# A change to a kernel

A Trainium2 kernel in raw Bass. Each change is traced through the code before it is run; then its result is given, and at the end why.

## The inputs

From the reference program:

~~~python
kernel_name = 'mk_gnn_preln_d4_gnn_r8_bb0fb2'
~~~

The reference program's inputs, by name, type and shape:

~~~text
x: float32 [6250, 128]
src: int32 [100000]
dst: int32 [100000]
edge_attr_128: float32 [100000, 128]
L0_gnn_W: float32 [128, 128]
L0_gnn_att_src: float32 [128]
L0_gnn_att_dst: float32 [128]
L0_gnn_bias: float32 [128]
L1_gnn_Wq: float32 [4, 128, 128]
L1_gnn_Wk: float32 [4, 128, 128]
L1_gnn_gamma: float32 [512]
L1_gnn_beta: float32 [512]
L1_gnn_Wr: float32 [512, 128]
L1_gnn_br: float32 [512]
L1_gnn_Wo: float32 [128, 512]
L1_gnn_bo: float32 [128]
L2_gnn_W_node: float32 [128, 128]
L2_gnn_b_node: float32 [128]
L2_gnn_W_e1: float32 [128, 128]
L2_gnn_b_e1: float32 [128]
L2_gnn_W_e2: float32 [128, 128]
L2_gnn_b_e2: float32 [128]
L2_gnn_W_fc1: float32 [128, 128]
L2_gnn_b_fc1: float32 [128]
L2_gnn_W_fc2: float32 [128, 128]
L2_gnn_b_fc2: float32 [128]
L3_gnn_W1: float32 [128, 256]
L3_gnn_b1: float32 [256]
L3_gnn_W2: float32 [256, 128]
L3_gnn_b2: float32 [128]
~~~

## The kernel

This version passes the check below. Parts that the changes do not touch are left out, as marked.

~~~python
from contextlib import ExitStack
import numpy as np
import concourse.bass as bass
from concourse import mybir
P = 128
C = 8
RING = 4
RING0 = 24
OVER_HT = 6
SHARED = 8
RING1 = 10
RING2 = 8
ROUND, GATHERED = 7, 4
# ... lines 14 to 39 left out
ds = bass.ds
# ... lines 41 to 51 left out
    def __init__(self, eng, sem, before=0):
        self.eng, self.sem, self.before, self.n = eng, sem, before, 0
    def add(self, ins):
        ins.then_inc(self.sem, 1)
        self.n += 1
        return ins
# ... lines 58 to 193 left out
def norm_phase(nc, k, m, name, table=None, x_from=None, x_kept=None, early=None, measured=True, product=None):
# ... lines 195 to 198 left out
    with ExitStack() as ctx:
# ... lines 200 to 216 left out
        def wait_rows(eng, g):
            if g in by_vector:
                eng.wait_ge(h_vector, by_vector.index(g) + 1)
            else:
                eng.wait_ge(h_scalar, G4 * (by_scalar.index(g) + 1))
        with nc.Block() as block:
# ... lines 223 to 318 left out
            def _(sp):
# ... lines 320 to 324 left out
                if early is not None:
                    sp.dma_start(m.src_idx[:], k.dram["src_tl"]).then_inc(early.idx_loaded, 16)
# ... lines 327 to 617 left out
def steps(eng, k, w, count, body, ring=RING):
    full = count // ring
    with eng.Fori(0, full) as i:
        for j in range(ring):
            body(lambda d, i=i, j=j: At(k, w, i, j + d, ring))
    for j in range(count % ring):
        body(lambda d, j=j: At(k, w, full, j + d, ring))
# ... lines 625 to 628 left out
def skewed(eng, count, place, slots, period=4):
    full = max(0, (count - 4) // period)
    def ends(first, last):
        for i in range(first, last):
            for offset, body in slots:
                if 0 <= i + offset < count:
                    body(place(0, i + offset))
    ends(-2, 2)
    if full:
        with eng.Fori(0, full) as turn:
            for i in range(2, 2 + period):
                for offset, body in slots:
                    body(place(turn, i + offset))
    ends(2 + period * full, count + 2)
def woven(eng, count, place, slots_of, period, before=None):
    full = (count - 4) // period
    def position(turn, i):
# ... lines 646 to 648 left out
        for offset, body in slots_of(None if plain else j):
            if offset is None:
                body(group)
            elif not isinstance(turn, int) or 0 <= i + offset < count:
                body(place(turn, i + offset))
# ... lines 654 to 662 left out
def over_chunks(eng, k, wide, body, ring=RING):
    if not wide:
        steps(eng, k, None, k.NC, lambda at: body(at(0)), ring)
    else:
        with eng.Fori(0, k.NW) as w:
            steps(eng, k, w, k.NC, lambda at: body(at(0)))
# ... lines 669 to 703 left out
def clear_bank(pe, m, bank, count, span=CW):
    pe.matmul(bank[:, 0:count * span], m.zeros[:], m.zeros[:, 0:span].unsqueeze(1).to_broadcast([1, count, span]), start=True, stop=False)
PARTS = 4
def wait_rows(eng, landed, uses):
    for part in landed:
        eng.wait_ge(part, uses * (16 * C // len(landed)))
def gather_part(pool, rows, idx, landed, table, q):
    per = C // len(landed)
    for t in range(q * per, (q + 1) * per):
        pool.indirect_dma_start(rows[:, t, :], None, table, bass.IndirectOffsetOnAxis(ap=idx[:, t:t + 1], axis=0)
                                ).then_inc(landed[q], 16)
def gather_chunk(pool, rows, idx, landed, table):
    for q in range(len(landed)):
        gather_part(pool, rows, idx, landed, table, q)
def gather_paced(pool, rows, idx, landed, table, turn, seen, ahead=None):
    parts = len(landed)
    for q in range(parts):
# ... lines 721 to 726 left out
        gather_part(pool, rows, idx, landed, table, q)
def gather_behind(pool, rows, idx, landed, table, seen, marks):
    per = C // (len(marks) + 1)
    for q in range(len(marks) + 1):
# ... lines 731 to 734 left out
        for t in range(q * per, (q + 1) * per):
            pool.indirect_dma_start(rows[:, t, :], None, table, bass.IndirectOffsetOnAxis(ap=idx[:, t:t + 1], axis=0)
# ... lines 737 to 739 left out
def copy_indices(pool, m, turn, b, count, ready):
    pool.tensor_copy(m.idx[b][:, 0:count * C], m.src_idx[:, ds(turn * (RING * C), count * C)]).then_inc(ready, 1)
def early_semaphores(nc, name):
    early = Names()
    early.gathered = [[nc.alloc_semaphore(f"{name}gathered{r}_{q}") for q in range(PARTS)] for r in range(RING1)]
    early.idx_ready = nc.alloc_semaphore(name + "idx_ready")
    early.idx_seen = nc.alloc_semaphore(name + "idx_seen")
    early.all = sum(early.gathered, []) + [early.idx_ready, early.idx_seen]
    return early
def early_rows(nc, name, rows, begun):
    early = Names()
    early.rows, early.begun = rows, begun
    early.gathered = [[nc.alloc_semaphore(f"{name}gathered{r}")] for r in range(len(rows))]
    early.idx_loaded, early.dst_loaded = nc.alloc_semaphore(name + "idx_loaded"), nc.alloc_semaphore(name + "dst_loaded")
    early.hT_kept = nc.alloc_semaphore(name + "hT_kept")
    early.all = sum(early.gathered, []) + [early.idx_loaded, early.dst_loaded, early.hT_kept]
    return early
def gather_straight(pool, k, m, early, table, first, count):
    over_hT = (RING0 - OVER_HT - 2) * C
    for n in range(first, min(first + count, len(early.rows) * C)):
        if n == over_hT:
            pool.wait_ge(early.hT_kept, 64)
        pool.indirect_dma_start(early.rows[n // C][:, n % C, :], None, table,
                                bass.IndirectOffsetOnAxis(ap=m.src_idx[:, n:n + 1], axis=0)).then_inc(early.gathered[n // C][0], 16)
def first_turn(pool, k, m, early, table):
    copy_indices(pool, m, 0, 0, turn_size(k, 0), early.idx_ready)
    pool.wait_ge(early.idx_ready, 1)
    pool.sem_inc(early.idx_seen, 1)
    for r in range(turn_size(k, 0)):
        gather_paced(pool, m.rows[r], m.idx[0][:, r * C:(r + 1) * C], early.gathered[r], table, 0, early.idx_seen,
                     early.gathered[r - 1] if r else None)
def gather_windows_of_ring(pool, k, m, s, table):
    for landed in s.gathered[0:RING]:
        wait_rows(pool, landed, 1)
        pool.sem_inc(s.idx_seen, 1)
    def chunk_rows(at):
        idx = s.idx[0][:, at.r * C:(at.r + 1) * C]
        pool.wait_ge(s.agg_ready, at.n + 1)
        pool.sem_inc(s.idx_seen, 1)
        pool.tensor_copy(idx, m.src_idx[:, ds(at.chunk * C, C)]).then_inc(s.idx_ready, 1)
        pool.wait_ge(s.idx_ready, at.n + 1)
        pool.sem_inc(s.idx_seen, 1)
        gather_chunk(pool, s.rows[at.r], idx, s.gathered_w[at.r], table)
    over_chunks(pool, k, True, chunk_rows)
def gather_ring(pool, k, m, s, table, begun, marks):
# ... lines 785 to 787 left out
    def copy(turn, b, count):
        pool.tensor_copy(s.idx[b][:, 0:count * C], m.src_idx[:, ds(turn * (ring * C), count * C)]).then_inc(s.idx_ready, 1)
    def one_turn(turn, b, first, count, following):
        pool.wait_ge(s.idx_ready, turn + 1)
        pool.sem_inc(s.idx_seen, 1)
        for r in range(first, count):
            if first == 0:
                pool.wait_ge(s.agg_ready, turn * ring + (r + 1 + RING - ring))
                pool.sem_inc(s.idx_seen, 1)
            if r == count - 1 and following:
                copy(turn + 1, 1 - b, following)
            if first == 0:
                gather_behind(pool, s.rows[r], s.idx[b][:, r * C:(r + 1) * C], s.gathered[r], table, s.idx_seen, marks(turn * ring, r - ring))
            else:
                gather_paced(pool, s.rows[r], s.idx[b][:, r * C:(r + 1) * C], s.gathered[r], table, turn, s.idx_seen,
                             s.gathered[r - 1] if r else None)
# ... lines 804 to 811 left out
def gather_by_window(pool, k, m, s, table):
    if s.early is not None:
        for landed in s.early.gathered:
            wait_rows(pool, landed, 1)
            pool.sem_inc(s.idx_seen, 1)
    def chunk_rows(at):
        idx = m.idx[0][:, at.r * C:(at.r + 1) * C]
        pool.wait_ge(s.rows_free[at.r], at.turn + 1)
        pool.sem_inc(s.idx_seen, 1)
        pool.tensor_copy(idx, m.src_idx[:, ds(at.chunk * C, C)]).then_inc(s.idx_ready, 1)
        pool.wait_ge(s.idx_ready, at.n + 1)
        pool.sem_inc(s.idx_seen, 1)
        gather_chunk(pool, m.rows[at.r], idx, s.gathered_w[at.r], table)
    over_chunks(pool, k, True, chunk_rows)
def gather_in_order(pool, k, m, s, table):
    first = 0 if s.early is None else 1
    idx_ready = s.idx_ready if s.early is None else s.early.idx_ready
    turns = -(-k.NC // RING)
    def one_turn(turn, b, count, ahead):
        pool.wait_ge(idx_ready, turn + 1)
        pool.sem_inc(s.idx_seen, 1)
        for r in range(count):
            pool.wait_ge(s.rows_free[r], turn + 1)
            pool.sem_inc(s.idx_seen, 1)
            if r == count - 1 and ahead:
                copy_indices(pool, m, turn + 1, 1 - b, ahead, idx_ready)
            gather_paced(pool, m.rows[r], m.idx[b][:, r * C:(r + 1) * C], s.gathered[r], table, turn, s.idx_seen,
                         s.gathered[r - 1] if r else None)
    if first == 0:
        copy_indices(pool, m, 0, 0, turn_size(k, 0), idx_ready)
# ... lines 842 to 848 left out
def gather_long_ring(pool, k, m, s, table, marks):
# ... lines 850 to 852 left out
    def copy(turn, b, count):
        pool.tensor_copy(s.idx[b][:, 0:count * C], m.src_idx[:, ds(turn * (ring * C), count * C)]).then_inc(s.idx_ready, 1)
    def one_turn(turn, b, count, following):
        pool.wait_ge(s.idx_ready, turn)
        pool.sem_inc(s.idx_seen, 1)
        for r in range(count):
            pool.wait_ge(s.rows_free[r % shared], (turn - 1) * (ring // shared) + (r // shared + 2))
            pool.sem_inc(s.idx_seen, 1)
            if r == count - 1 and following:
                copy(turn + 1, 1 - b, following)
            gather_behind(pool, s.rows[r], s.idx[b][:, r * C:(r + 1) * C], s.gathered[r], table, s.idx_seen, marks(turn * ring, r - ring))
# ... lines 864 to 870 left out
def gather_freed(pool, k, m, s, table, marks):
# ... lines 872 to 874 left out
    def copy(turn, b, count):
        pool.tensor_copy(s.idx[b][:, 0:count * C], m.src_idx[:, ds(turn * (ring * C), count * C)]).then_inc(s.idx_ready, 1)
    def one_turn(turn, b, count, following, first=False):
        pool.wait_ge(s.idx_ready, turn + 1)
        pool.sem_inc(s.idx_seen, 1)
        for r in range(count):
            pool.wait_ge(s.rows_free[r], turn + 1)
            pool.sem_inc(s.idx_seen, 1)
            if r == count - 1 and following:
                copy(turn + 1, 1 - b, following)
            if first:
                gather_paced(pool, s.rows[r], s.idx[b][:, r * C:(r + 1) * C], s.gathered[r], table, turn, s.idx_seen,
                             s.gathered[r - 1] if r else None)
            else:
                gather_behind(pool, s.rows[r], s.idx[b][:, r * C:(r + 1) * C], s.gathered[r], table, s.idx_seen, marks(turn * ring, r - ring))
# ... lines 890 to 899 left out
def arrived(s, at):
    return (s.gathered if at.w is None else s.gathered_w)[at.r]
def edge_resources(nc, m, ctx, name, onehots=2, early=None, onehot_width=CW):
# ... lines 903 to 910 left out
    s.gathered = [[sem(f"gathered{b}_{q}") for q in range(PARTS)] for b in range(RING)] if early is None else early.gathered
    s.gathered_w = s.gathered if early is None else [[sem(f"gathered_w{b}")] for b in range(RING)]
    s.idx_ready, s.idx_seen = sem("idx_ready"), sem("idx_seen")
    s.agg_ready, s.agg_free, s.added = sem("agg_ready"), sem("agg_free"), sem("added")
# ... lines 915 to 920 left out
    at = s.onehot[b] if len(s.onehot) == 2 else s.onehot[0]
# ... lines 922 to 933 left out
def attention_edges(nc, k, m, acc, ad, early):
    STEPS = C + 7
    with ExitStack() as ctx:
# ... lines 937 to 949 left out
        s.idx = [sb(f"idx{b}", [P, len(s.rows) * C], I32) for b in range(2)]
        with nc.Block() as block:
# ... lines 952 to 967 left out
            def _(v):
# ... lines 969 to 973 left out
                def path(wide):
                    W = CW if wide else W_NARROW
                    weights = weights_of[wide]
                    if wide:
                        for landed in early.gathered:
# ... lines 979 to 1002 left out
                    def add(at):
                        S = span_of(wide)
                        cols = ds(chunk_window(v, k, m, at), S)
                        v.wait_ge(s.agg_ready, at.n + 1)
                        for n, (window, part) in enumerate(((acc[:, 0, cols], slice(0, P)), (acc[0:HALF, 1, cols], slice(0, HALF)),
                                                            (acc[HALF:P, 1, cols], slice(HALF, P)))):
                            v.tensor_tensor(window, window, agg[at.b][part, n * S:(n + 1) * S], ALU.add).then_inc(s.added, 1)
                        v.wait_ge(s.added, 3 * at.n + 3)
                        v.sem_inc(s.agg_free, 1)
                        v.sem_inc(s.rows_free[at.r], 1)
# ... lines 1013 to 1038 left out
class Round:
    def __init__(self, number, half, static):
        self.n, self.b, self.half, self.static = number, number % 2 if static else None, half, static
def rounds_of(k):
    count = k.NC // ROUND
    return count, k.NC - count * ROUND
def over_rounds(eng, k, body):
    count, rest = rounds_of(k)
    assert count > LEAD + 2 and rest <= GATHERED and LEAD % 2 == 0
    loops = (count - 1 - LEAD) // 2
    for n in range(LEAD):
        body(Round(n, n // 2, True))
    with eng.Fori(0, loops) as i:
        for b in range(2):
            at = Round(i * 2 + (LEAD + b), i + LEAD // 2, False)
            at.b = b
            body(at)
    for n in range(LEAD + 2 * loops, count):
        body(Round(n, n // 2, True))
def plan_counts(v, k, m, planned, tile_first, tile_last, plan, fit):
    T = rounds_of(k)[0] * ROUND * C
# ... lines 1060 to 1069 left out
    at = tile_first.bitcast(F32)
# ... lines 1071 to 1086 left out
    ch.step(v.tensor_scalar(whole_no, m.src_idx[:], P - 1, None, ALU.bitwise_and))
    ch.step(v.tensor_copy(m.low[:], whole_no))
    ch.step(v.tensor_scalar(whole_no, m.src_idx[:], 7, None, ALU.logical_shift_right))
# ... lines 1090 to 1097 left out
def mixed_sum_edges(nc, k, m, name, table, x_to):
    NB = -(-k.N // P)
    rows_of = table[0:NB * P, :]
    GATHER = GATHERED
    L = (ROUND - GATHER) * C
# ... lines 1103 to 1107 left out
    rounds, rest = rounds_of(k)
    shares = [NB * 3 * n // (L - 1) for n in range(L)]
    LAG = LEAD - 1
    woven_count = rounds - LAG
    NORM = G4 + 7
    whole_by = lambda n: max(ROUND * (n - 1) + GATHER - 1, ROUND * (n - 1) + GATHER if SHARES // 2 * SHARE >= C else 0)
    assert all(PER_GROUP * (n - LAG + 1) <= whole_by(n) for n in range(LAG, rounds))
    assert GATHER % 2 == 0 and rest == 0 and woven_count <= woven_groups(k)
    assert max(banks[n + 1] - banks[n] for n in range(SHARE)) * SHARE_COLS <= 512
    with ExitStack() as ctx:
# ... lines 1118 to 1123 left out
        more = [sb(f"rows{n}", [P, C, P], F32) for n in range(2 * GATHER - RING)]
# ... lines 1125 to 1142 left out
        idx = [sb(f"idx{b}", [P, GATHER * C], I32) for b in range(2)]
# ... lines 1144 to 1150 left out
        s.gathered = [[sem(f"gathered{b}_{q}") for q in range(PARTS)] for b in range(len(slots))]
        s.gathered_w = s.gathered
        s.idx_ready, s.idx_seen = sem("idx_ready"), sem("idx_seen")
        s.agg_ready, s.agg_free, s.added = sem("agg_ready"), sem("agg_free"), sem("added")
# ... lines 1155 to 1167 left out
        late_y = lambda g: (agg[1], out_ps[rounds % 2])[g % 2]
        with nc.Block() as block:
            @block.sync
            def _(sp):
                groups = lambda of, g: of.rearrange("(n p) d -> p n d", p=P)[:, g * G4:(g + 1) * G4, :]
                for i, g in enumerate(pair):
                    sp.dma_start(x_of[i][:], groups(k.dram["x_dram"], g)).then_inc(x_loaded[i], 16)
                for t, d in ((w1, k.dram["W1"]), (w2, k.dram["W2"]), (b1, k.dram["b1"]), (bias, k.dram["b2"].partition_broadcast(P))):
                    sp.dma_start(t[:], d).then_inc(weights_loaded, 16)
                for i, g in enumerate(pair):
                    sp.wait_ge(h_ready, G4 * i + blocks_of(g))
                    sp.dma_start(groups(table, g)[:, 0:blocks_of(g), :], node_h[i].rearrange("p (b d) -> p b d", d=P)[:, 0:blocks_of(g), :]
                                 ).then_inc(table_stored, 16)
                for i, g in enumerate(pair):
                    sp.wait_ge(node_added, i + 1)
                    sp.dma_start(groups(k.dram["x_dram"], g), x_of[i][:]).then_inc(x_stored, 16)
                sp.wait_ge(x_stored, 32)
                for g in range(2):
                    sp.dma_start(x_of[g][:], groups(k.dram["x_dram"], g)).then_inc(x_loaded[g], 16)
                for g in range(k.NG):
                    sp.wait_ge(y_added, g + 2)
                    sp.dma_start(groups(x_to, g), x_of[g % 2][:]).then_inc(x_kept, 16)
                    if g + 2 < k.NG:
                        sp.wait_ge(x_kept, 16 * (g + 1))
                        sp.dma_start(x_of[g % 2][:], groups(k.dram["x_dram"], g + 2)).then_inc(x_loaded[g % 2], 16)
                sp.wait_ge(x_kept, 16 * k.NG)
                sp.wait_ge(weights_loaded, 64)
                sp.wait_ge(table_stored, 32)
            @block.gpsimd
            def _(pool):
                pool.iota(number_i, [[1, COLS]], base=0, channel_multiplier=0).then_inc(number_ready, 1)
                pool.wait_ge(table_stored, 32)
                def gather_round(at):
                    for j in range(GATHER):
                        r = GATHER * at.b + j
                        ahead = s.gathered[r - 1] if j else None
                        pool.wait_ge(s.rows_free[r], at.half + 1)
                        pool.sem_inc(s.idx_seen, 1)
                        if at.static and at.n < 2:
                            first = (at.n * ROUND + j) * C
                            gather_paced(pool, slots[r], m.src_idx[:, first:first + C], s.gathered[r], rows_of, at.half, s.idx_seen, ahead)
                        else:
                            if j == 0:
                                pool.wait_ge(s.idx_ready, at.n - 1)
                                pool.sem_inc(s.idx_seen, 1)
# ... lines 1213 to 1232 stand in the diff
                def relu(g, half, z):
                    act.wait_ge(z_ready, 2 * g + (half + 1))
                    if half == 0:
                        act.wait_ge(y_ready, g + 1)
                    act.activation(mid[:, half, 0:z.shape[1]], z, ACT.Relu, bias=b1[:, half:half + 1]).then_inc(mid_ready, 1)
                def node_lows():
                    for n, (func, scale, bias) in enumerate(((ACT.Abs, 1.0, 0.0), (ACT.Exp, -1.0, 0.0), (ACT.Ln, 1.0, 1.0))):
                        for i, g in enumerate(pair):
                            cols = slice(0, blocks_of(g) * P)
                            if n == 0:
                                act.wait_ge(node_z_ready, i + 1)
                            else:
                                act.wait_ge(node_low_ready, 2 * (n - 1) + i + 1)
                            act.activation(node_low[i][:, cols], (node_low if n else node_z)[i][:, cols], func, bias=bias, scale=scale).then_inc(node_low_ready, 1)
                def node_rows():
                    for i, g in enumerate(pair):
                        act.wait_ge(norm_chain, (i + 1) * NORM)
                        act.activation(node_rstd[:, i, :], node_mv[:, i, :, 1], ACT.Ln, bias=m.eps[:]).then_inc(log_ready, 1)
                        act.wait_ge(log_ready, i + 1)
                        act.activation(node_rstd[:, i, :], node_rstd[:, i, :], ACT.Exp, scale=-0.5).then_inc(rstd_ready, 1)
                    for i, g in enumerate(pair):
                        act.wait_ge(node_shift_ready, i + 1)
                        for b in range(blocks_of(g)):
                            act.activation(node_h[i][:, b * P:(b + 1) * P], x_of[i][:, b, :], ACT.Relu,
                                           bias=node_shift[:, i, b:b + 1], scale=node_rstd[:, i, b:b + 1]).then_inc(h_ready, 1)
                def narrow():
                    def keep(n, b, t):
                        share, bank = t // SHARE, t % SHARE
                        blocks = slice(banks[bank], banks[bank + 1])
                        place = count_ps[bank][:, 0:(banks[bank + 1] - banks[bank]) * SHARE_COLS]
                        act.wait_ge(counted, n * L + (t + 1 + SHARE))
                        act.activation(counts[b][:, blocks, share * SHARE_COLS:(share + 1) * SHARE_COLS],
                                       place.rearrange("p (n w) -> p n w", w=SHARE_COLS), ACT.Copy).then_inc(count_free, 1)
                    def body(at):
                        if at.static and at.n == 0:
                            act.wait_ge(parted, 10)
                            act.wait_ge(product_ready, 6)
                            act.wait_ge(table_stored, 32)
                        else:
                            act.wait_ge(products, at.n)
                        for t in range(L):
                            if not (at.static and at.n == rounds - 1):
                                keep(at.n + 1, 1 - at.b, t)
                            if t in (13, 16) and not (at.static and at.n < LAG):
                                relu(at.n - LAG, t // 16, agg[1][:])
# ... lines 1278 to 1282 left out
                    over_rounds(act, k, body)
# ... lines 1284 to 1295 left out
            def _(v):
# ... lines 1297 to 1365 left out
                def wide_path():
                    def make(at):
                        onehot_of(v, m, s, at.chunk, at.w, at.b)[1].then_inc(onehot_ready, 1)
                    def add(at):
                        window = acc[:, ds(chunk_window(v, k, m, at), CW)]
                        v.wait_ge(s.agg_ready, at.n + 1)
                        v.tensor_tensor(window, window, agg[at.b][:, 0:CW], ALU.add).then_inc(s.added, 1)
                        v.wait_ge(s.added, at.n + 1)
                        v.sem_inc(s.agg_free, 1)
                        v.sem_inc(s.rows_free[at.r], 1)
                    v.sem_inc(s.agg_free, 2)
                    for step in (node_take, node_bias, node_middle, node_to_x, node_shifts, node_turned):
                        step()
                    v.wait_ge(product_taken, 6)
                    v.wait_ge(weights_loaded, 64)
                    over_chunks_lagged(v, k, True, make, add, lambda w: next_window(v, m, windows, w))
                    late_groups(0, k.NG)
                def narrow():
                    def hots(n, t, first=False):
                        tile = n * (ROUND * C) + (GATHER * C + t)
                        if t % SHARE == 0 and not (first and t == 0):
                            v.wait_ge(counted, n * L + t)
                        q = t % HOTS
                        if t % SHARE == 0:
                            v.tensor_tensor(low_hot[q // SHARE][:], number_b[:].unsqueeze(1).to_broadcast([P, SHARE, P]),
                                            m.low[:, ds(tile, SHARE)].unsqueeze(2).to_broadcast([P, SHARE, P]), ALU.is_equal).then_inc(hot_ready, 1)
                        v.tensor_scalar(key_hot[q][:], number[:, 0:NB * SHARE_WIDTH[q % SHARE]], m.key[:, ds(tile, 1)], None,
                                        ALU.is_equal).then_inc(hot_ready, 1)
                    def make(n, j):
                        chunk = n * ROUND + j
                        v.tensor_tensor(place_hot[j % 2][:].rearrange("p (t w) -> p t w", w=W_NARROW),
                                        m.iota_f[:, 0:W_NARROW].unsqueeze(1).to_broadcast([P, C, W_NARROW]),
                                        m.place_f[:, ds(chunk * C, C)].unsqueeze(2).to_broadcast([P, C, W_NARROW]),
                                        ALU.is_equal).then_inc(placed_ready, 1)
                    def add(n, b, j):
                        g = n * GATHER + j
                        base = v.value_load(m.base_i[0:1, ds((n * ROUND + j) * C, 1)], min_val=0, max_val=k.N - 1)
                        window = acc[:, ds(base, SPAN)]
                        v.wait_ge(s.agg_ready, g + 1)
                        v.tensor_tensor(window, window, agg[0][:, 0:SPAN], ALU.add).then_inc(s.added, 1)
                        v.wait_ge(s.added, g + 1)
                        v.sem_inc(s.agg_free, 1)
                        v.sem_inc(s.rows_free[GATHER * b + j], 1)
                    def windows_of(n, b, half):
                        v.wait_ge(products, n + 1)
                        for i in range(half * SHARES // 2, (half + 1) * SHARES // 2):
                            base = v.value_load(m.base_i[0:1, ds((n * ROUND + GATHER) * C + i * SHARE, 1)], min_val=0, max_val=k.N - 1)
# ... lines 1413 to 1418 stand in the diff
                        for t in range(L):
                            if t == 1 and not second:
                                add(n - 1, 1 - b, 2)
                            if t == 2:
                                make(n, 0)
                            if t == 5 and not (at.static and n < LEAD):
# ... lines 1425 to 1430 stand in the diff
                                windows_of(n - 1, 1 - b, 0 if t == 10 else 1)
                            if t == 12:
                                add(n, b, 0)
                            if t == 13:
                                make(n, 2)
                            if t == 20:
                                add(n, b, 1)
                            if t == 21:
                                make(n, 3)
                            if not (at.static and n == rounds - 1):
                                hots(n + 1, t)
                    v.sem_inc(window_added, 2 * SHARES)
                    v.sem_inc(s.agg_free, 1)
                    node_take()
                    node_bias()
                    for t in range(L):
                        hots(0, t, True)
                        if t == 0:
                            node_middle()
                        if t == SHARE - 1:
                            node_to_x()
                            node_shifts()
                        if t == 7:
                            node_turned()
                        if t == 9:
                            node_parts()
                    v.wait_ge(product_taken, 6)
                    v.wait_ge(weights_loaded, 64)
                    over_rounds(v, k, body)
                    b = rounds % 2
# ... lines 1461 to 1469 stand in the diff
            def _(pe):
                def node_first():
                    for i, g in enumerate(pair):
                        count = blocks_of(g) * P
                        pe.matmul(out_ps[i][:, 0:count], wf1[:], acc[:, g * GN:g * GN + count], start=True, stop=True).then_inc(product_ready, 1)
                def node_second():
                    for i, g in enumerate(pair):
                        pe.wait_ge(product_taken, i + 1)
                        pe.wait_ge(node_mid_ready, i + 1)
                        for b in range(blocks_of(g)):
                            cols = slice(b * P, (b + 1) * P)
                            ins = pe.matmul(out_ps[i][:, cols], node_mid[i][:, cols], wf2[:], start=True, stop=True)
                        ins.then_inc(product_ready, 1)
                def node_turn():
                    for i, g in enumerate(pair):
                        pe.wait_ge(product_taken, 2 + i + 1)
                        pe.wait_ge(h_ready, G4 * i + blocks_of(g))
                        for b in range(blocks_of(g)):
                            cols = slice(b * P, (b + 1) * P)
                            ins = pe.transpose(out_ps[i][:, cols], node_h[i][:, cols], m.ident[:])
                        ins.then_inc(product_ready, 1)
                def z_product(g, half, z):
                    pe.matmul(z, w1[:, half * P:(half + 1) * P], acc[:, ds(g * GN, z.shape[1])], start=True, stop=True).then_inc(z_ready, 1)
                def y_product(g, y, count=G4):
                    pe.wait_ge(mid_ready, 2 * g + 2)
                    for q in range(count):
                        cols = slice(q * P, (q + 1) * P)
                        for half in range(2):
                            ins = pe.matmul(y[:, cols], mid[:, half, cols], w2[:, half, :], start=(half == 0), stop=(half == 1))
                    ins.then_inc(y_ready, 1)
                def late_group(g, between=lambda: None):
                    if g >= 2:
                        pe.wait_ge(mid_ready, 2 * g - 2)
                    pe.wait_ge(y_added, g)
                    for half in range(2):
                        z_product(g, half, late_z(g, half))
                    between()
                    y_product(g, late_y(g), blocks_of(g))
                def wide_path():
                    node_first()
# ... lines 1510 to 1522 left out
                    pe.wait_ge(s.added, k.NW * k.NC)
# ... lines 1524 to 1526 left out
                def narrow():
                    def sums(n, half, b, j):
                        g, r, bank = n * GATHER + j, GATHER * b + j, agg[0]
                        rel = bases_of(pe, nc, k, m.rel_i, n * ROUND + j, None, SPAN - W_NARROW)
                        pe.wait_ge(s.agg_free, g + 1)
                        clear_bank(pe, m, bank, 1, SPAN)
                        wait_rows(pe, s.gathered[r], half + 1)
# ... lines 1534 to 1558 left out
                    def begin(n, b):
                        pe.wait_ge(count_free, n * L + (L + SHARE))
                        pe.wait_ge(window_added, n * SHARES + SHARES)
                    def body(at):
                        n, b = at.n, at.b
                        start_up = at.static and n == 0
                        if start_up:
                            pe.wait_ge(parted, 10)
                            pe.wait_ge(product_taken, 6)
                        for t in range(L):
                            if not (at.static and n == rounds - 1):
                                build(n + 1, t)
                            if t == 0 and not start_up:
                                sums(n - 1, at.half - 1 + b, 1 - b, GATHER - 1)
                            if t == 1:
                                begin(n, b)
                            if t >= 1:
                                multiply(n, b, shares[t - 1], shares[t])
                            if t in (6, 12, 18):
                                sums(n, at.half, b, t // 6 - 1)
                            if t in (13, 16, 20) and not (at.static and n < LAG):
                                g = n - LAG
                                if t == 13:
                                    pe.wait_ge(window_added, n * SHARES + (SHARES + SHARES // 2))
                                    pe.wait_ge(y_added, g + 1)
                                    z_product(g, 0, agg[1][:])
                                if t == 16:
                                    pe.wait_ge(mid_ready, 2 * g + 1)
                                    z_product(g, 1, agg[1][:])
                                if t == 20:
                                    y_product(g, agg[1])
                    pe.sem_inc(counted, SHARE)
                    pe.sem_inc(count_free, SHARE)
                    node_first()
                    node_second()
                    for t in range(L):
                        build(0, t)
                        if t == SHARE - 1:
                            node_turn()
                    pe.wait_ge(weights_loaded, 64)
                    over_rounds(pe, k, body)
                    sums(rounds - 1, (rounds - 1) // 2, (rounds - 1) % 2, GATHER - 1)
                    pe.wait_ge(window_added, (rounds + 2) * SHARES)
                    for g in range(woven_count, k.NG):
                        late_group(g)
                pe.sem_inc(y_ready, 1)
                both_paths(pe, m, lambda wide: wide_path() if wide else narrow(), m.fits_i)
def split_rows(v, parted, before, rows, left, parts):
    ch = Chain(v, parted, before)
    ch.step(v.tensor_copy(parts[0], rows))
    ch.step(v.tensor_tensor(left, rows, parts[0], ALU.subtract))
    ch.step(v.tensor_copy(parts[1], left))
    ch.step(v.tensor_tensor(left, left, parts[1], ALU.subtract))
    ch.step(v.tensor_copy(parts[2], left))
def filter_edges(nc, k, m, acc, table):
    E = C * P
    SETUP = 15
    with ExitStack() as ctx:
        s, sb, sem = edge_resources(nc, m, ctx, "e2_")
        more = [sb(f"rows{r}", [P, C, P], F32) for r in range(RING2 - RING)]
        s.rows = m.rows + [rows[:] for rows in more]
        s.rows_free += [sem(f"rows_free{r}") for r in range(RING, RING2)]
        s.gathered += [[sem(f"gathered{r}_{q}") for q in range(PARTS)] for r in range(RING, RING2)]
        s.idx = [sb(f"idx{b}", [P, RING2 * C], I32) for b in range(2)]
        two = lambda n: [sb(f"{n}{b}", [P, E], F32) for b in range(2)]
        w1, w2, b1 = sb("w1", [P, P], F32), sb("w2", [P, P], F32), sb("b1", [P, 1], F32)
        b2, b2_part, b2_sum = sb("b2", [3, P], F32), sb("b2_part", [3, P], BF16), sb("b2_sum", [3, P], F32)
        b2_parts, ones_b = sb("b2_parts", [3, G4, P], BF16), sb("ones_b", [3, P], BF16)
        edge, low1, low2, filt1, message = two("edge"), two("low1_"), two("low2_"), two("filt1_"), two("message")
        soft = sb("soft", [P, E], F32)
        neg_b1, shift1 = sb("neg_b1", [P, 1], F32), sb("shift1", [P, 3], F32)
        z1 = ctx.enter_context(nc.psum_tensor("e2_z1", [P, E], F32))
        z2 = [ctx.enter_context(nc.psum_tensor(f"e2_z2_{b}", [P, E], F32)) for b in range(2)]
        agg = [ctx.enter_context(nc.psum_tensor(f"e2_agg{n}", [P, 512], F32)) for n in range(2)]
        wf1, wf2, bf1, bf2 = m.node_weights
        node_z, node_top, node_low = [sb("node_z", [P, GN], F32)], [sb("node_top", [P, GN], F32)], [sb("node_low", [P, GN], F32)]
        node_mid, node_h = node_top, [sb("node_h", [P, G4, P], F32)]
        node_stats, node_mv = sb("node_stats", [P, G4, 6], F32), sb("node_mv", [P, 2, G4, 2], F32)
        node_rstd, node_shift = sb("node_rstd", [P, 2, G4], F32), sb("node_shift", [P, 2, G4], F32)
        node_loaded, x_loaded, x_stored = sem("node_loaded"), sem("x_loaded"), sem("x_stored")
        biased, node_z_ready, node_top_ready, node_low_chain, node_mid_ready = (
            sem(n) for n in ("biased", "node_z_ready", "node_top_ready", "node_low_chain", "node_mid_ready"))
        product_ready, product_taken, added_x, norm_chain, h_ready, h_stored = (
            sem(n) for n in ("product_ready", "product_taken", "added_x", "norm_chain", "h_ready", "h_stored"))
        NORM = G4 + 7
        PARTED = 5
        log_ready, rstd_ready, node_shift_ready = sem("log_ready"), sem("rstd_ready"), sem("node_shift_ready")
# ... lines 1646 to 1661 left out
        def weave(eng, slots_of, before=None):
# ... lines 1663 to 1666 left out
        with nc.Block() as block:
# ... lines 1668 to 1707 left out
            def _(pe):
# ... lines 1709 to 1713 left out
                def path(wide):
# ... lines 1715 to 1756 left out
                    def slots_of(j):
                        def group_step(g):
                            chunks = g * PER_GROUP + (PER_GROUP + j + 5)
                            pe.wait_ge(z1_free, min(chunks, k.NC + 1) if isinstance(g, int) else chunks)
                            if j == 1:
                                pe.wait_ge(s.added, g * PER_GROUP + (PER_GROUP + 1))
# ... lines 1763 to 1779 left out
                    pe.wait_ge(s.added, k.NC * (k.NW if wide else 1))
# ... lines 1781 to 1861 left out
            def _(v):
# ... lines 1863 to 1885 left out
                def path(wide):
# ... lines 1887 to 1908 left out
                    def add(at):
                        S = span_of(wide)
                        window = acc[:, ds(chunk_window(v, k, m, at), S)]
                        v.wait_ge(s.agg_ready, at.n + 1)
                        v.tensor_tensor(window, window, agg[at.b][:, 0:S], ALU.add).then_inc(s.added, 1)
                        v.wait_ge(s.added, at.n + 1)
                        v.sem_inc(s.agg_free, 1)
# ... lines 1916 to 1991 left out
def softmax_edges(nc, k, m, acc, shift_row, top, den, early):
    SHIFTS, LOGITS_N = 10, 6
    with ExitStack() as ctx:
        s, sb, sem = edge_resources(nc, m, ctx, "e1_", onehots=1, early=early)
        s.rows = m.rows + [m.hT[:, n * C * P:(n + 1) * C * P].rearrange("p (t d) -> p t d", d=P) for n in range(RING1 - RING)]
        s.idx = [sb(f"idx{b}", [P, RING1 * C], I32) for b in range(2)]
# ... lines 1998 to 2031 left out
        with nc.Block() as block:
# ... lines 2033 to 2146 left out
            def _(v):
# ... lines 2148 to 2153 left out
                def path(wide):
# ... lines 2155 to 2217 left out
                    def add(at):
                        base = chunk_window(v, k, m, at)
                        S = span_of(wide)
                        window, faded = acc[:, :, ds(base, S)], acc[:, :, ds(base, W)]
                        v.tensor_tensor(faded, faded, over(fade[at.b][:], [P, HEADS, W]), ALU.mult).then_inc(s.added, 1)
                        v.wait_ge(s.agg_ready, at.n + 1 + RING)
                        v.sem_inc(weights_read, 1)
                        v.wait_ge(s.added, 2 * at.n + 1)
                        v.tensor_tensor(window, window, agg[at.b][:, 0:HEADS * S].rearrange("p (h w) -> p h w", w=S), ALU.add).then_inc(s.added, 1)
                        v.wait_ge(s.added, 2 * at.n + 2)
                        v.sem_inc(s.agg_free, 1)
# ... lines 2229 to 2445 left out
def softmax_output(nc, k, m, acc, shift_row, top, den, factor, x_kept):
# ... lines 2447 to 2449 left out
    PARTS = 4
# ... lines 2451 to 2691 left out
def build(nc, k):
# ... lines 2693 to 2699 left out
    with ExitStack() as whole:
        m.src_idx = sbuf(whole, "src_idx", [P, k.T], I32)
# ... lines 2702 to 2713 left out
        m.idx = [sbuf(whole, f"idx{b}", [P, RING * C], I32) for b in range(2)]
# ... lines 2715 to 2827 left out
~~~

## The check

Each version is built for the chip and then run in the instruction-level simulator with its race detector on. The run must end, and the outputs must be finite and agree with the reference within bounds. A version can fail by a data race, a semaphore race, a deadlock, NaN or inf, wrong values, a read of memory that it has not written, or a refusal by the build. The simulator fills memory that was never written with NaN and refuses most reads of bytes that still belong to an earlier tile.

## Change 1, to the kernel above

~~~diff
--- before.py
+++ after.py
@@ -1213,20 +1213,8 @@
                             steps_of = ((11, 12, 14), (17, 18, 20), (23, 24, 26), (29, 30, 32))[j]
                             gather_behind(pool, slots[r], idx[at.b][:, j * C:(j + 1) * C], s.gathered[r], rows_of, s.idx_seen,
                                           [(counted, at.n * L + (t + 1 + SHARE - L)) for t in steps_of])
-                def copy_next(at, count):
-                    b = 1 - at.b
-                    if not (at.static and at.n < 3):
-                        for j in range(GATHER):
-                            wait_rows(pool, s.gathered[GATHER * b + j], at.half + at.b)
-                            pool.sem_inc(s.idx_seen, 1)
-                    pool.tensor_copy(idx[b][:, 0:count * C], m.src_idx[:, ds((at.n + 1) * (ROUND * C), count * C)]).then_inc(s.idx_ready, 1)
                 def narrow():
-                    def body(at):
-                        gather_round(at)
-                        if not (at.static and at.n == 0):
-                            if not (at.static and at.n == rounds - 1):
-                                copy_next(at, GATHER)
-                    over_rounds(pool, k, body)
+                    over_rounds(pool, k, gather_round)
                 both_paths(pool, m, lambda wide: gather_by_window(pool, k, m, s, rows_of) if wide else narrow(), m.fits_i)
             @block.scalar
             def _(act):
@@ -1413,6 +1401,8 @@
                             window = acc[:, ds(base, SHARE_COLS)]
                             v.wait_ge(window_added, n * SHARES + (i + 2 * SHARES))
                             v.tensor_tensor(window, window, out_ps[b][:, i * SHARE_COLS:(i + 1) * SHARE_COLS], ALU.add).then_inc(window_added, 1)
+                    def next_indices(n, b):
+                        v.tensor_copy(idx[1 - b][:], m.src_idx[:, ds((n + 1) * (ROUND * C), GATHER * C)]).then_inc(s.idx_ready, 1)
                     def body(at):
                         n, b = at.n, at.b
                         second = at.static and n == 0
@@ -1425,6 +1415,8 @@
                                 to_x(n - LEAD, b, at.half - (LEAD // 2 - 1), agg[1])
                             if t == 8 and not second:
                                 add(n - 1, 1 - b, 3)
+                                if not (at.static and n == rounds - 1):
+                                    next_indices(n, b)
                             if t == 9:
                                 make(n, 1)
                             if t in (10, 17) and not second:
@@ -1461,9 +1453,9 @@
                     add(rounds - 1, 1 - b, 2)
                     g = woven_count - 1
                     to_x(g, g % 2, g // 2 + 1, agg[1])
-                    add(rounds - 1, 1 - b, 3)
                     for half in range(2):
                         windows_of(rounds - 1, 1 - b, half)
+                    add(rounds - 1, 1 - b, 3)
                     late_groups(woven_count, k.NG)
                 both_paths(v, m, lambda wide: wide_path() if wide else narrow(), m.fits_i)
             @block.tensor
~~~

### Trace

1. The diff, hunk by hunk.
   - Hunk 1a (gpsimd): removes `copy_next`. That drops its `wait_rows` on `s.gathered[GATHER * b + j]`, its `idx_seen` increments, the `tensor_copy` into `idx[b]` and the `idx_ready` increment.
   - Hunk 1b: `narrow` now runs only `gather_round`.
   - Hunk 2 (vector): adds `next_indices(n, b)`, which writes `idx[1 - b]` from `m.src_idx` and increments `s.idx_ready`.
   - Hunk 3: calls it at `t == 8`, after `add(n - 1, 1 - b, 3)`, for rounds 1 to rounds-2.
   - Hunk 4 (vector tail): moves `add(rounds - 1, 1 - b, 3)` from before both `windows_of` calls to after them. The moved add touches `acc`, `agg[0]`, `s.agg_ready`, `s.added`, `s.agg_free` and `s.rows_free`.

2. Do the counts of `idx_ready` still match? The old copy ran for n = 1 .. rounds-2, one increment each. The new call has the same range, since `not second` excludes n = 0. Round 2 waits `s.idx_ready, at.n - 1` = 1, met by body 1. Round 3 waits 2, met by body 2. The last round waits rounds-2, met by body rounds-2. Rounds 0 and 1 read `m.src_idx` directly. Body 1 has b = 1 and writes `idx[0]`; round 2 reads `idx[0]`. The slice starts at 2*56 = 112 columns and is 32 long, equal to the `[P, GATHER * C]` buffer. In the narrow path vector is now the only source of these increments, and the wide path's pool increments stand on the other branch. Counts and slices agree.

3. Is the overwrite ordered with gathers that still read the buffer? In body 3 (b = 1), `idx[0]` is rewritten after round 2 used it. Before it vector executes add(2, ., 3), which waits `s.agg_ready, g + 1` with g = 11. PE's `sums` for that chunk first executes `wait_rows(pe, s.gathered[r], half + 1)`, and chunks j = 0, 1, 2 had the same. Each part waits 16*C/4 = 32 per use, so all index columns' DMAs have delivered their full completions. The Trainium skill's DMA page says the full increment means that the data landed. The chain gathered → PE → `agg_ready` → vector replaces the removed pool waits. It also orders the earlier vector write of that buffer, through `idx_ready` and the gathers.

4. Can the later index copy close a cycle? Round n's indices now come at vector body n-1, t = 8. That point needs add(n-2, ., 3), hence PE's sums at body n-1, t = 0, hence round n-2's gathers. Those use indices written in body n-3. Round n is first consumed by PE at body n, t = 6. For n = 4: indices in body 3 at t = 8, needing round 2's rows, whose indices came in body 1. The pacing marks of `gather_round` for n = 4 are `counted` values for tiles built in bodies 2 and 3, and PE does not need round 4 rows for those. No cycle appears, only a shorter lead for the gathers.

5. Is the new copy legal and exact? It is an int32 to int32 SBUF copy on Vector. The Vector page gives the engine's compute as fp32, exact for integers below 2^24. The indices are node numbers, and `acc` holds one fp32 column per node in SBUF, so N is far below that. `m.src_idx` is already read by vector in `plan_counts`. The write comes before the pool read through `idx_ready`. The removed `idx_seen` increments went with their waits, and no printed line waits on an absolute `idx_seen` value.

6. The tail on vector itself: can the moved add read an `acc` column that the last share is still writing? `windows_of` waits `window_added` for n*SHARES + i + 2*SHARES before each share, so all shares but the last have completed. The last share's `tensor_tensor` is followed directly by the add, which waits only `agg_ready`, already met. The Vector page gives no safety to a read right after a write with no semaphore and no other DVE op between them. Overlap needs the last share's window, at the end of chunk rounds*7-1, to meet the window of chunk rounds*7-4. `SPAN`, `SHARE_COLS` and the data are not printed, so this stays possible only.

7. Who reads `acc` next? PE's tail is `sums(rounds - 1, ..., GATHER - 1)`, then `pe.wait_ge(window_added, (rounds + 2) * SHARES)`, then `late_group(g)` from `woven_count`. `z_product` reads `acc[:, ds(g * GN, z.shape[1])]`. Initial 2*SHARES plus rounds*SHARES makes (rounds+2)*SHARES, so the wait is met by the last share's increment.

8. In the old order the final `add` stood before both `windows_of` calls and closed with `v.wait_ge(s.added, g + 1)`. The final `window_added` value therefore implied that the add had finished. In the new order that value is reached before the add is even issued. Does another PE wait cover it?
   - `sums` for the last chunk waits `s.agg_free, g + 1`, which the previous chunk's add gives. The last add's own `agg_free` increment has no waiter in the narrow tail.
   - `late_group` waits `mid_ready, 2 * g - 2`, from scalar work on earlier groups.
   - `late_group` waits `y_added, g`. SP stores group g at `g + 2`, so value g means that group g-2 was added. For g = `woven_count` that is group woven_count-2, and for the next it is woven_count-1, whose `to_x` stands before the moved add.
   - Only from woven_count+2 on would the wait reach a `to_x` that vector issues after the add.
   Nothing orders the add against the first two late groups' products.

9. Does the unordered pair touch the same bytes? With `rest == 0` the moved add is for chunk NC-4, near the end of the nodes if chunks follow destination order, and the late groups are the last ones. The add reads and writes `acc` over `SPAN` columns there while PE reads up to `GN` columns per group. With one or two late groups that window is probably in an unordered one. The number of late groups and `late_z` are in left-out lines. If `late_z` hands out `agg[0]`, PE's write would also meet the add's read of that bank, which the PSUM page calls a collision. That part is not shown.

10. Weighing. The index move closes through `wait_rows(pe, s.gathered[r], half + 1)` and `agg_ready`, with correct counts. The tail swap loses what `window_added` used to imply: PE may multiply the last columns of `acc` before or while chunk NC-4's sum is added. The race detector should report this before any value comparison does. Wrong values would be the secondary effect, and the adjacent vector add a lesser possibility. A pass remains only if the window misses the first late groups and no bank is shared. The forecast is a data race in the tail.

Verdict before the run: it fails with a data race (chance of passing: 17 in 100).

### Result

The version failed with a data race.

~~~text
RaceCondition: Single-core race (core 0)
WRITE(m_hT) without proper synchronization with prior op READ(m_hT) which is PE instruction #14075, but this WRITE is only synchronized with PE instructions through #14073.
Prior Instruction I-39411 :  PE Matmult out=[dt.float32@e3_count3_set:[[512, 128], [1, 512]]] in=[dt.float32@m_hT_set+5632:[[6656, 128], [1, 512]], dt.float32@e3_w1_set+128:[[256, 128], [1, 128]]] start_tensor_calc=True stop_tensor_calc=True tile_size=(128, 128) tile_position=(0, 0)  update:S[e3_z_ready]++1
Current Instruction I-34473 : DVE TensorTensor out=[dt.float32@m_hT_set:R[DVE_tmp_34476][[6656, 128], [1, 96]]] in=[dt.float32@m_hT_set:R[DVE_tmp_34476][[6656, 128], [1, 96]], dt.float32@e3_agg0_set:[[512, 128], [1, 96]]] op=AluOpType.add  update:S[e3_added]++1
~~~

## Trying a fix

Step 8 found it. DVE `I-34473`, the moved `add` updating `e3_added`, writes `m_hT`; PE `#14075`, likely `z_product` in `late_group`, reads it. PE's `window_added` wait no longer covers that add. PE must wait for its `s.added`; step 6's adjacent vector overlap, if there is one, needs a wait too.

~~~diff
--- before.py
+++ after.py
@@ -1456,4 +1456,5 @@
                     for half in range(2):
                         windows_of(rounds - 1, 1 - b, half)
+                    v.wait_ge(window_added, (rounds + 2) * SHARES)
                     add(rounds - 1, 1 - b, 3)
                     late_groups(woven_count, k.NG)
@@ -1592,4 +1593,5 @@
                     sums(rounds - 1, (rounds - 1) // 2, (rounds - 1) % 2, GATHER - 1)
                     pe.wait_ge(window_added, (rounds + 2) * SHARES)
+                    pe.wait_ge(s.added, rounds * GATHER)
                     for g in range(woven_count, k.NG):
                         late_group(g)
~~~

The last add has `g + 1` equal to `rounds * GATHER`, so PE's new wait covers its read and write before any late product. PE has already issued the `sums` that feeds it, so no cycle forms. The vector wait counts 2 + rounds times `SHARES`, met by the last share. Remaining risks are a left-out use of `s.added` and a fault in the index move that the first one hid; both look small. Chance of passing: 88 in 100.

The patched version passed the check.

The run confirms that the patched version passes the check; it was not run on a chip. PE's wait cures the reported race and gives up only the overlap of the late products with the last add. No run tested the vector wait alone. In the last round's `body`, where `hots` is skipped, the last share of each half, at `t == 10` and `t == 17`, precedes `add(n, b, 0)` or `add(n, b, 1)` with no `window_added` wait between them. The change did not touch those lines, and whether those windows overlap is not printed; if they do, the same wait belongs there.

## Why change 1 failed

The deciding rule is in the code and in the message: two engines that touch the same columns need a wait that joins the read to the write. The Trainium skill's overview calls unsynchronised engines on one memory a real hazard. Before the change the add's closing `v.wait_ge(s.added, g + 1)` stood ahead of the shares and protected these lines. On a chip PE could multiply columns that lack this sum; not run, and the window's start is in a register.

The trace in hindsight. Step 8 decided it. One overstatement there: "reached before the add is even issued". The last share increments on completion, when the add may already be queued; the value merely does not depend on it.

The result settles step 9's bank doubt for the reported product: its output is `e3_count3`, not `agg[0]`. Step 9 rested on left-out lines for `late_z` and the group count.

Step 6 calls the add's `agg_ready` wait "already met". No printed line shows that: the shares wait for `products` and `window_added`, and PE runs the last `sums` after `over_rounds`, so the wait may still hold the add. Step 6's possible second fault was never reported. The patched version puts a `window_added` wait there, but whether the two windows overlap is unknown. The counts of steps 2, 3, 4 and 7 hold on recount.

To carry over. When an accumulation is moved past another that shares its destination, list each consumer that waits only on the other one's semaphore, and check that some wait still covers the moved write.
